# A change to a kernel

A Trainium2 kernel in raw Bass. Each change is traced through the code before it is run; then its result is given, and at the end why.

## The inputs

From the reference program:

~~~python
kernel_name = 'mk_flamingo_gated_d1_seqx_r8_66e871'
~~~

The reference program's inputs, by name, type and shape:

~~~text
x: float32 [8, 256, 128]
ctx_1024: float32 [8, 64, 128]
g_xattn: float32 [1]
g_ffn: float32 [1]
L0_xattn_Wq: float32 [128, 128]
L0_xattn_bq: float32 [128]
L0_xattn_Wk: float32 [128, 128]
L0_xattn_bk: float32 [128]
L0_xattn_Wv: float32 [128, 128]
L0_xattn_bv: float32 [128]
L0_xattn_Wo: float32 [128, 128]
L0_xattn_bo: float32 [128]
L0_ffn_w_router: float32 [128, 8]
L0_ffn_w1: float32 [8, 128, 512]
L0_ffn_b1: float32 [8, 512]
L0_ffn_w2: float32 [8, 512, 128]
L0_ffn_b2: float32 [8, 128]
~~~

## The kernel

This version passes the check below. Parts that the changes do not touch are left out, as marked.

~~~python
import concourse.bass as bass
import numpy as np
from concourse import mybir
from contextlib import ExitStack
F32 = mybir.dt.float32
BF16 = mybir.dt.bfloat16
I32 = mybir.dt.int32
U32 = mybir.dt.uint32
ALU = mybir.AluOpType
ACT = mybir.ActivationFunctionType
AX = mybir.AxisListType
P = 128
B, S, D = 8, 256, 128
N = 64
HEADS = 16
HD = D // HEADS
TOPK = 32
E_N = 8
F = 512
FC = F // P
TILES = B * S // P
PAIRS = HEADS // 2
VW = 2 * HD + 2
SCALE = float(HD) ** -0.5
NEG = -3.0e38
DROP = -float(2 ** 100)
# ... lines 27 to 38 stand in the diff
C_UPTO = C_EDGE + CT
C_UNIT = C_UPTO + E_N * E_N
# ... lines 41 to 47 stand in the diff
        def sb(name, shape, dt=F32):
            return ctx.enter_context(nc.sbuf_tensor(name, shape, dt))
        def ps(name, shape):
            return ctx.enter_context(nc.psum_tensor(name, shape, F32))
        def sem(name):
            return ctx.enter_context(nc.semaphore(name))
# ... lines 54 to 56 left out
        head_mask = const[:, C_HM:C_HM + HEADS]
        iota8 = const[:, C_IOTA:C_IOTA + E_N]
        edges = const[:, C_EDGE:C_EDGE + CT]
        upto_mask = const[:, C_UPTO:C_UPTO + E_N * E_N]
# ... lines 61 to 66 stand in the diff
        wv = sb("wv", [P, D])
        wo = sb("wo", [P, D])
        wr = sb("wr", [P, E_N])
        ctx_t = sb("ctx_t", [P, B, 2, N])
# ... lines 71 to 75 left out
        tg = sb("tg", [P, 2])
# ... lines 77 to 86 left out
        hi = sb("hi", [P, HEADS, HN])
        pairs = sb("pairs", [P, 2, 2 * HEADS, HN])
        rest = sb("rest", [P, 2 * HEADS, HN])
        ranks = sb("ranks", [P, 2 * HEADS, HALF])
        cross = sb("cross", [P, HEADS, HALF])
        limit = sb("limit", [P, HEADS])
# ... lines 93 to 100 stand in the diff
        p_t = sb("p_t", [P, PAIRS, P])
        rden = sb("rden", [P, HEADS])
        cn = sb("cn", [P, D])
        c_t = sb("c_t", [P, P])
        x1_all = sb("x1_all", [P, TILES, D])
        stats2 = sb("stats2", [P, 6])
# ... lines 107 to 112 left out
        idx8 = sb("idx8", [P, 8], U32)
        idxf = sb("idxf", [P, 1])
        dl = sb("dl", [P, 8])
        el = sb("el", [P, 8])
        esum = sb("esum", [P, 1])
        share = sb("share", [P, 1])
        share_all = sb("share_all", [P, TILES])
        chosen = sb("chosen", [P, TILES, E_N], BF16)
        before = sb("before", [P, P], BF16)
# ... lines 122 to 132 left out
        expert_f = sb("expert_f", [1, UNITS])
        expert = sb("expert", [1, CHUNKS, UNITS], I32)
        zeros = sb("zeros", [P, D])
        w_ring = sb("w_ring", [P, sum(RINGS), WW])
# ... lines 137 to 159 stand in the diff
        k_mm, k_ready, kb_zero, kb_ready = sem("k_mm"), sem("k_ready"), sem("kb_zero"), sem("kb_ready")
        v_mm, vb_zero, v_ready = sem("v_mm"), sem("vb_zero"), sem("v_ready")
        st1_raw, st1, var1, rsq1, r1 = sem("st1_raw"), sem("st1"), sem("var1"), sem("rsq1"), sem("r1")
# ... lines 163 to 169 stand in the diff
        pv_mm, rden_ready, cn_ready, c_mm, ct_ready, o_mm = sem("pv_mm"), sem("rden_ready"), sem("cn_ready"), sem("c_mm"), sem("ct_ready"), sem("o_mm")
        x1_ready = sem("x1_ready")
        st2_raw, st2, var2, rsq2, r2 = sem("st2_raw"), sem("st2"), sem("var2"), sem("rsq2"), sem("r2")
        xn2_kept = sem("xn2_kept")
        xn2_ready, x2_mm, x2_ready, l_mm = sem("xn2_ready"), sem("x2_mm"), sem("x2_ready"), sem("l_mm")
        top_ready, dl_ready, el_ready, idx_ready = sem("top_ready"), sem("dl_ready"), sem("el_ready"), sem("idx_ready")
        share_a, idxf_ready, share_ready, chosen_ready = sem("share_a"), sem("idxf_ready"), sem("share_ready"), sem("chosen_ready")
        rank_mm, plan = sem("rank_mm"), sem("plan")
        slot_ready, expert_ready, scattered, cleared = sem("slot_ready"), sem("expert_ready"), sem("scattered"), sem("cleared")
        zeros_set, before_set = sem("zeros_set"), sem("before_set")
        w_in = [sem(f"w_in{i}") for i in range(sum(RINGS))]
        xs_in = [sem(f"xs_in{i}") for i in range(sum(RINGS))]
        xs_mm, xs_ready, h_mm, h_ready, y_mm, y_ready = (sem("xs_mm"), sem("xs_ready"), sem("h_mm"), sem("h_ready"),
                                                        sem("y_mm"), sem("y_ready"))
        y_out, out_ready, stored = sem("y_out"), sem("out_ready"), sem("stored")
        y_in = [[sem(f"y_in{ch}_{tt}") for tt in range(CT)] for ch in range(CHUNKS)]
        block = ctx.enter_context(nc.Block())
        class Unit:
            def __init__(self, chunk, turn, r, even=0):
                self.chunk, self.slot, self.uses = chunk, PLACES[chunk][r], turn + 1
                self.j = turn * RINGS[chunk] + r
                self.n = self.j + chunk * UNITS
                self.par = even if type(turn) is not int else self.n % 2
        def unit(chunk, j):
            return Unit(chunk, j // RINGS[chunk], j % RINGS[chunk])
        def run(step_of, first, last):
# ... lines 196 to 202 stand in the diff
                    for k in range(k, min(a, last)):
                        peeled(k)
                    with eng.Fori(a // 2, b // 2) as i:
                        for par in range(2):
                            cs = range(2 * (par - FIRST_UNITS), 2 * (par - FIRST_UNITS) + 2) if a >= FIRST_UNITS else ()
                            step_of(i * 2 + par, par, None, i,
                                    [Unit(0, i + c // RINGS[0], c % RINGS[0], c % 2) for c in cs])
                    k = b
# ... lines 211 to 226 stand in the diff
            return k is None or k - lag >= n
        @block.sync
        def _(sp):
            sp.dma_start(x_all[:, 0:2, :], t["x"][:, 0:2, :]).then_inc(x_first, 16)
# ... lines 231 to 233 left out
            sp.dma_start(x_all[:, 2:TILES, :], t["x"][:, 2:TILES, :]).then_inc(x_rest, 16)
            sp.wait_ge(zeros_set, 1)
            for ch in range(CHUNKS):
                sp.dma_start(t["xs"][ch].rearrange("(j p) d -> p j d", p=P),
                             zeros[:].unsqueeze(1).to_broadcast([P, UNITS, D])).then_inc(cleared, 16)
# ... lines 239 to 243 left out
            def load_rows(u):
                sp.dma_start(xs_ring[:, u.slot, :], t["xs"][u.chunk][bass.ds(u.j * P, P), :]).then_inc(xs_in[u.slot], 16)
            def first_loads(ch):
                sp.wait_ge(expert_ready, ch + 1)
                for r in range(RINGS[ch]):
                    load_weights(unit(ch, r), unit_expert(unit(ch, r)))
                sp.wait_ge(scattered, 16 * CT * (ch + 1))
                for r in range(RINGS[ch]):
                    load_rows(unit(ch, r))
            def store_then_load(u, ahead):
                if ahead:
# ... lines 255 to 261 stand in the diff
            def stores_and_loads(ch):
                ring = RINGS[ch]
                turns = (UNITS - ring) // ring
                with sp.Fori(0, turns) as i:
# ... lines 266 to 275 stand in the diff
                    sp.wait_ge(out_ready, ch * CT + tt + 2)
                    sp.dma_start(t["out"][:, ch * CT + tt:ch * CT + tt + 2, :], y_back[:, ch, tt:tt + 2, :]).then_inc(stored, 16)
            sp.wait_ge(stored, 16 * TILES // 2)
        @block.gpsimd
        def _(pool):
            nc.gpsimd.memset(zeros[:], 0.0).then_inc(zeros_set, 1)
            nc.gpsimd.memset(ones_row[:], 1.0).then_inc(consts_set, 1)
# ... lines 283 to 294 stand in the diff
                pool.nop(nofuse=True)
                nc.gpsimd.tensor_scalar(r_[:, 2:3], mv_[:, 1:2], EPS, None, ALU.add).then_inc(var_sem, 1)
                pool.wait_ge(var_sem, n + 1)
# ... lines 298 to 300 left out
                nc.gpsimd.tensor_scalar(r_[:, 1:2], mv_[:, 0:1], r_[:, 0:1], -1.0, ALU.mult, ALU.mult).then_inc(r_sem, 1)
            def spread_keys(b):
                nc.gpsimd.tensor_tensor(kb[:, b, :, :], k_t[:, b, :].unsqueeze(1).to_broadcast([P, HEADS, N]),
                                        head_mask.unsqueeze(2).to_broadcast([P, HEADS, N]),
                                        ALU.mult).then_inc(kb_ready, 1)
            def scatter(ch, tiles):
                pool.wait_ge(cleared, 16 * CHUNKS)
                pool.wait_ge(slot_ready, ch + 1)
                pool.wait_ge(xn2_kept, CT * (ch + 1))
                for tt in tiles:
                    nc.gpsimd.indirect_dma_start(
                        t["xs"][ch], bass.IndirectOffsetOnAxis(slot[:, ch, tt:tt + 1], 0),
                        xn2_all[:, ch * CT + tt, :], None).then_inc(scattered, 16)
            def gather(ch):
                pool.wait_ge(y_out, 16 * UNITS * (ch + 1))
                for tt in range(CT):
# ... lines 317 to 326 stand in the diff
                        pool.wait_ge(p_mm, k - 1)
                    nc.gpsimd.tensor_tensor(z_sb[:, par].rearrange("p j (h n) -> p (j h) n", h=2), s_sb[:, par],
                                            row_max[:, par].unsqueeze(2).to_broadcast([P, HEADS, N]),
                                            ALU.subtract).then_inc(z_ready, 1)
# ... lines 331 to 350 left out
        def _(act):
            act.dma_start(wk[:], t["wk"]).then_inc(w_kv, 16)
            act.dma_start(ctx_t[:], t["ctx"]).then_inc(w_kv, 16)
# ... lines 354 to 362 left out
            def norm(xin, r_, out, r_sem, n, out_sem):
                act.wait_ge(r_sem, n + 1)
                nc.scalar.activation(out, xin, ACT.Identity, scale=r_[:, 0:1], bias=r_[:, 1:2]).then_inc(out_sem, 1)
            def unit_rows(u):
                act.wait_ge(xs_mm, u.n + 1)
                act.wait_ge(h_mm, u.n + 1)
                nc.scalar.activation(xs_t[:, u.par, :], ps_xs, ACT.Copy).then_inc(xs_ready, 1)
            def unit_hidden(u):
                act.wait_ge(h_mm, u.n + 3)
                act.wait_ge(y_mm, u.n + 1)
                for c in range(FC):
                    last = nc.scalar.activation(h_t[:, u.par, c, :], ps_h[u.par][:, c, :], ACT.Relu,
                                                bias=w_ring[:, u.slot, 2 * F + c:2 * F + c + 1])
# ... lines 376 to 387 stand in the diff
                    if later(kk, 2, 1):
                        act.wait_ge(xn2_kept, k - 2)
                    norm(x1_all[:, bass.ds(k - 2, 1), :], rstd2, xn2[:, par, :], r2, k - 2, xn2_ready)
                if rou:
                    act.wait_ge(x2_mm, k - 1)
                    nc.scalar.activation(xn2_t[:], ps_x2, ACT.Copy).then_inc(x2_ready, 1)
                if u[0]:
                    unit_hidden(u[0])
                if rou:
                    act.wait_ge(dl_ready, k - 1)
                    nc.scalar.activation(el[:], dl[:], ACT.Exp, accum_out=esum[:]).then_inc(el_ready, 1)
# ... lines 399 to 405 left out
                if has(kk, -1):
                    act.wait_ge(s_mm, k + 2)
                    if later(kk, -1, 2):
                        act.wait_ge(z_ready, k)
                        act.wait_ge(drop_ok, k)
                    nc.scalar.activation(s_sb[:, nxt], ps_s[:], ACT.Copy).then_inc(s_ready, 1)
                if u[0]:
                    unit_out(u[0])
                if att:
# ... lines 415 to 417 left out
                    nc.scalar.activation(c_t[:], ps_c, ACT.Copy).then_inc(ct_ready, 1)
                if has(kk, -2):
                    norm(x_all[:, bass.ds(k + 2, 1), :], rstd[:, par, :], xn[:, par, :], r1, k + 2, xn_ready)
                    act.wait_ge(xt_mm, k + 3)
                    nc.scalar.activation(xn_t[:, par, :], ps_xt, ACT.Copy).then_inc(xt_ready, 1)
# ... lines 423 to 425 left out
                    nc.scalar.activation(q_t[:, par, :], ps_q, ACT.Identity, bias=bq[:]).then_inc(q_ready, 1)
                if has(kk, -1):
                    act.wait_ge(paired, 2 * k + 3)
                    if later(kk, -1, 2):
                        act.wait_ge(removed, 2 * k)
                    nc.scalar.activation(pairs[:, nxt, HEADS:2 * HEADS, :], hi[:], ACT.Copy, scale=-1.0).then_inc(negated, 1)
                if u[1]:
                    unit_hidden(u[1])
                if sel:
# ... lines 435 to 447 stand in the diff
                    for hh in range(2):
                        rows = slice(64 * hh, 64 * hh + 64)
                        src = ps_p[rows, :, :].rearrange("p b (j h d) -> p b j h d", h=2, d=HD)[:, :, :, hh, :]
                        nc.scalar.activation(vb[rows, :, :, hh * HD:hh * HD + HD], src, ACT.Copy).then_inc(v_ready, 1)
                    act.wait_ge(w_late, 64)
                    nc.scalar.activation(tg[:], gates[:], ACT.Tanh).then_inc(gate_ready, 1)
            act.wait_ge(w_kv, 80)
# ... lines 455 to 462 stand in the diff
                src = rest[:] if r else pairs[:, par]
# ... lines 464 to 475 stand in the diff
                with dve.Fori(0, TOPK // 8):
                    dve.drain()
                    for h in range(HEADS):
# ... lines 479 to 485 left out
            def check_ties(k, par, kk):
                if not has(kk, 1):
                    return
# ... lines 489 to 500 stand in the diff
                dve.wait_ge(plan, p0)
                nc.vector.tensor_reduce(n_units[:], full[:], AX.X, ALU.add).then_inc(plan, 1)
                dve.wait_ge(plan, p0 + 1)
                nc.vector.tensor_tensor(upto[:], n_units[:].unsqueeze(1).to_broadcast([P, E_N, E_N]),
                                        upto_mask.rearrange("p (a b) -> p a b", b=E_N), ALU.mult).then_inc(plan, 1)
                dve.wait_ge(plan, p0 + 2)
                nc.vector.tensor_reduce(last_unit[:], upto[:], AX.X, ALU.add).then_inc(plan, 1)
                dve.wait_ge(plan, p0 + 3)
                nc.vector.tensor_tensor(first_unit[:], last_unit[:], n_units[:], ALU.subtract).then_inc(plan, 1)
# ... lines 510 to 516 stand in the diff
                nc.vector.tensor_tensor(past[:], last_unit[0:1, :].unsqueeze(1).to_broadcast([1, UNITS, E_N]),
                                        unit_no[0:1, :].unsqueeze(2).to_broadcast([1, UNITS, E_N]), ALU.is_le).then_inc(plan, 1)
                dve.wait_ge(plan, p0 + 7)
                nc.vector.tensor_copy(slot[:, ch, :], slot_f[:]).then_inc(slot_ready, 1)
                dve.wait_ge(plan, p0 + 8)
                nc.vector.tensor_reduce(expert_f[:], past[:], AX.X, ALU.add).then_inc(plan, 1)
                dve.wait_ge(plan, p0 + 9)
                nc.vector.tensor_scalar(expert[:, ch, :], expert_f[:], float(E_N - 1), None, ALU.min).then_inc(expert_ready, 1)
            def combine(ch):
                for tt in range(CT):
                    tile = ch * CT + tt
                    dve.wait_ge(y_in[ch][tt], 16)
                    nc.vector.scalar_tensor_tensor(y_back[:, ch, tt, :], y_back[:, ch, tt, :], share_all[:, tile:tile + 1],
# ... lines 530 to 568 stand in the diff
                    if kk == 0:
                        dve.wait_ge(x_rest, 16)
                    if later(kk, -2, 2):
# ... lines 572 to 615 stand in the diff
                        dve.wait_ge(gate_ready, 1)
                    x1 = x1_all[:, bass.ds(k - 1, 1), :].rearrange("p a d -> p (a d)")
                    nc.vector.scalar_tensor_tensor(x1, ps_o, tg[:, 0:1],
# ... lines 619 to 642 stand in the diff
            run(step, -2, TILES + 2)(dve)
            dve.wait_ge(chosen_ready, TILES)
            dispatch(1)
            dve.wait_ge(share_ready, TILES)
# ... lines 647 to 649 left out
        def _(pe):
            def unit_rows(u, fronts):
                pe.wait_ge(xs_in[u.slot], u.uses * 16)
                pe.wait_ge(xs_ready, u.n + 2)
                pe.wait_ge(q_ready, fronts)
                nc.tensor.transpose(ps_xs, xs_ring[:, u.slot, :], ident).then_inc(xs_mm, 1)
            def unit_hidden(u):
                pe.wait_ge(w_in[u.slot], u.uses * 16)
                pe.wait_ge(h_ready, u.n + 1)
                pe.wait_ge(xs_ready, u.n + 3)
                for c in range(FC):
                    last = nc.tensor.matmul(ps_h[u.par][:, c, :], w_ring[:, u.slot, c * P:c * P + P],
                                            xs_t[:, u.par, :], start=True, stop=True)
                last.then_inc(h_mm, 1)
            def unit_out(u):
                pe.wait_ge(y_ready, u.n + 1)
                pe.wait_ge(h_ready, u.n + 3)
                y = ps_y[u.par]
                for c in range(FC):
                    nc.tensor.matmul(y, h_t[:, u.par, c, :], w_ring[:, u.slot, F + c * D:F + c * D + D],
                                     start=(c == 0), stop=False)
                nc.tensor.matmul(y, ones_row[:], w_ring[0:1, u.slot, 2 * F + FC:WW], start=False, stop=True).then_inc(y_mm, 1)
# ... lines 672 to 678 stand in the diff
                    left = CT - 1 - tt
                    nc.tensor.matmul(ps_rank[:, tt + 1:CT, :], ones_bf[:],
                                     own[:, tt:tt + 1, :].to_broadcast([P, left, E_N]), start=False, stop=(left == 1))
                for tt in range(CT):
                    last = nc.tensor.matmul(ps_total, ones_bf[:], own[:, tt, :], start=(tt == 0), stop=(tt == CT - 1))
                last.then_inc(rank_mm, 1)
            def step(k, par, kk, half, units):
                nxt = (par + 1) % 2
# ... lines 687 to 696 stand in the diff
                    pe.wait_ge(count_read, k if kk is None or kk <= TILES else TILES)
                    nc.tensor.transpose(ps_x2, xn2[:, par, :], ident).then_inc(x2_mm, 1)
                    pe.wait_ge(x2_ready, k - 1)
# ... lines 700 to 702 left out
                if att:
                    pe.wait_ge(drop_ok, k)
                    pe.wait_ge(z_ready, k)
                    if kk == 1:
                        pe.wait_ge(drop_id_set, 1)
                    pe.wait_ge(s_ready, (k + 1) if kk is None or kk < TILES else TILES)
                    for j in range(PAIRS):
                        nc.tensor.matmul(ps_p[:, j, :], z_sb[:, nxt, j, :], ident, start=True, stop=False, is_transpose=True)
                        last = nc.tensor.matmul(ps_p[:, j, :], drop[:, nxt, 2 * j:2 * j + 2, :].rearrange("p h n -> p (h n)"),
                                                drop_id[:], start=False, stop=True)
                    last.then_inc(p_mm, 1)
# ... lines 714 to 717 left out
                if att:
# ... lines 719 to 721 left out
                    for j in range(PAIRS):
                        last = nc.tensor.matmul(ps_pv[:, j, :], p_t[:, j, :],
# ... lines 724 to 726 left out
                if has(kk, -1):
                    pe.wait_ge(q_ready, k + 2)
                    pe.wait_ge(kb_ready, B if kk is None or kk > 1 else next_batch + 1)
# ... lines 730 to 733 left out
                    for hh in range(2):
                        last = nc.tensor.matmul(ps_s[:, 8 * hh:8 * hh + 8, :], q_t[:, nxt, :],
                                                kb[:, bass.ds(next_batch, 1), 8 * hh:8 * hh + 8, :].rearrange("p a h n -> p (a h n)"),
                                                start=True, stop=True)
                    last.then_inc(s_mm, 1)
# ... lines 739 to 748 left out
                if has(kk, -2):
                    pe.wait_ge(xn_ready, k + 3)
                    if later(kk, -2, 1):
# ... lines 752 to 757 stand in the diff
                        pe.wait_ge(w_q, 32)
                    nc.tensor.matmul(ps_q, wq[:], xn_t[:, par, :], start=True, stop=True).then_inc(q_mm, 1)
                if u[1]:
# ... lines 761 to 778 stand in the diff
                last = nc.tensor.matmul(ps_p[:, b, :], ones_row[:], bv_row[:], start=False, stop=True)
            last.then_inc(v_mm, 1)
# ... lines 781 to 788 stand in the diff
    a = {n: np.asarray(v) for n, v in inputs.items()}
    L = "L0_xattn_"
    M = "L0_ffn_"
# ... lines 792 to 829 left out
~~~

## The check

Each version is built for the chip and then run in the instruction-level simulator with its race detector on. The run must end, and the outputs must be finite and agree with the reference within bounds. A version can fail by a data race, a semaphore race, a deadlock, NaN or inf, wrong values, a read of memory that it has not written, or a refusal by the build. The simulator fills memory that was never written with NaN and refuses most reads of bytes that still belong to an earlier tile.

## Change 1, to the kernel above

~~~diff
--- before.py
+++ after.py
@@ -27,12 +27,14 @@
 HN = N // 2
 HALF = TOPK // 2
 DROPPED = P * HEADS * (N - TOPK)
+REMOVED = P * 2 * HEADS * 8
 EPS = 1e-5
 CHUNKS = 2
 CT = TILES // CHUNKS
 UNITS = CT + E_N - 1
-RINGS = (4, 5)
-PLACES = ((0, 1, 2, 3), (4, 5, 6, 7, 8))
+RINGS = (4, 6)
+PLACES = (range(0, 4), range(4, 10))
+TURN_FIRST = 1
 WW = 2 * F + FC + D
 C_ID, C_HM, C_IOTA = 0, 128, 144
 C_EDGE = C_IOTA + E_N
@@ -41,7 +43,9 @@
 C_BEFORE = C_UNIT + UNITS
 C_W = C_BEFORE + P
 LOOPS = ((4, 8), (10, 14))
+PLANS, PLACED = 10, 6
 FIRST_UNITS = 10
+TILE_UNITS = 2 * (TILES - FIRST_UNITS)
 def build(nc, t):
     ctx = ExitStack()
     with ctx:
@@ -61,6 +65,8 @@
         unit_no = const[:, C_UNIT:C_UNIT + UNITS]
         ones_row = sb("ones_row", [1, P])
         ones_col = sb("ones_col", [P, 1])
+        removed_weight = sb("removed_weight", [P, 1])
+        less_dropped = sb("less_dropped", [1, 1])
         half_neg = sb("half_neg", [P, 1])
         wq = sb("wq", [P, D])
         wk = sb("wk", [P, D])
@@ -93,8 +99,10 @@
         row_max = sb("row_max", [P, 2, HEADS])
         z_sb = sb("z_sb", [P, 2, PAIRS, P])
         drop = sb("drop", [P, 2, HEADS, N], BF16)
-        count = sb("count", [P, 1])
-        count_all = sb("count_all", [1, 1], I32)
+        top_mark = sb("top_mark", [P, 2 * HEADS, HN], BF16)
+        count = sb("count", [P, 3])
+        count_sq = sb("count_sq", [1, 2])
+        count_off = sb("count_off", [1, 1])
         work = sb("work", [P, HEADS, N])
         work8 = sb("work8", [P, HEADS, 8])
         drop_id = sb("drop_id", [P, P], BF16)
@@ -137,23 +145,22 @@
         xs_ring = sb("xs_ring", [P, sum(RINGS), D])
         xs_t = sb("xs_t", [P, 2, P])
         h_t = sb("h_t", [P, 2, FC, P])
-        y_all = sb("y_all", [P, UNITS, D])
+        y_all = sb("y_all", [P, 2 * UNITS, D])
         y_back = sb("y_back", [P, CHUNKS, CT, D])
         ps_s = ps("ps_s", [P, HEADS, N])
         ps_p = ps_s[:].rearrange("p (j h) n -> p j (h n)", h=2)
         ps_h = [ps(f"ps_h{i}", [P, FC, P]) for i in range(2)]
-        ps_y01 = [ps(f"ps_y{i}", [P, 512]) for i in range(2)]
-        ps_y = [b[:, 0:D] for b in ps_y01]
-        ps_rank = ps_y01[0][:, D:D + CT * E_N].rearrange("p (t e) -> p t e", e=E_N)
-        ps_total = ps_y01[0][:, D + CT * E_N:D + (CT + 1) * E_N]
+        ps_y = [ps(f"ps_y{i}", [P, 512])[:, 0:D] for i in range(2)]
         ps_front = ps("ps_front", [P, 512])
         ps_xt, ps_q, ps_xs = ps_front[:, 0:128], ps_front[:, 128:256], ps_front[:, 256:384]
+        ps_rank = ps_front[:, 384:384 + CT * E_N].rearrange("p (t e) -> p t e", e=E_N)
+        ps_total = ps_front[:, 384 + CT * E_N:384 + (CT + 1) * E_N]
         ps_att = ps("ps_att", [P, 512])
         ps_pv = ps_att[:, 0:PAIRS * VW].rearrange("p (j v) -> p j v", v=VW)
         ps_c = ps_x2 = ps_att[:, 144:272]
         ps_o = ps_att[:, 272:400]
         ps_l = ps_att[:, 400:408]
-        ps_count = ps_att[0:1, 408:409]
+        ps_count = ps_att[0:1, 408:410]
         x_first, x_rest = sem("x_first"), sem("x_rest")
         w_q, w_kv, w_late, w_moe, consts_in = sem("w_q"), sem("w_kv"), sem("w_late"), sem("w_moe"), sem("consts_in")
         consts_set, gate_ready = sem("consts_set"), sem("gate_ready")
@@ -163,7 +170,7 @@
         xn_ready, xt_mm, xt_ready, q_mm, q_ready = sem("xn_ready"), sem("xt_mm"), sem("xt_ready"), sem("q_mm"), sem("q_ready")
         s_mm, s_ready = sem("s_mm"), sem("s_ready")
         paired, max_ready, negated = sem("paired"), sem("max_ready"), sem("negated")
-        found, removed = sem("found"), sem("removed")
+        found, marked, penalised, removed = sem("found"), sem("marked"), sem("penalised"), sem("removed")
         crossed, limit_ready, drop_ready, z_ready = sem("crossed"), sem("limit_ready"), sem("drop_ready"), sem("z_ready")
         count_mm, count_read, drop_ok = sem("count_mm"), sem("count_read"), sem("drop_ok")
         drop_id_set, p_mm, pt_ready = sem("drop_id_set"), sem("p_mm"), sem("pt_ready")
@@ -196,7 +203,7 @@
             def go(eng):
                 def peeled(k):
                     j = 2 * (k - FIRST_UNITS)
-                    js = range(j, UNITS if k == TILES + 1 else j + 2) if FIRST_UNITS <= k else ()
+                    js = range(j, j + 2) if FIRST_UNITS <= k < TILES else ()
                     step_of(k, k % 2, k, k // 2, [unit(0, j) for j in js])
                 k = first
                 for a, b in LOOPS:
@@ -211,16 +218,27 @@
                 for k in range(k, last):
                     peeled(k)
             return go
-        def second_chunk(eng, rows, hidden, out):
-            rows(unit(1, 0))
-            rows(unit(1, 1))
-            hidden(unit(1, 0))
-            for j in range(UNITS):
-                if j + 2 < UNITS:
-                    rows(unit(1, j + 2))
-                if j + 1 < UNITS:
-                    hidden(unit(1, j + 1))
-                out(unit(1, j))
+        def units_after(eng, rows, hidden, out):
+            first = [unit(0, j) for j in range(TILE_UNITS, UNITS)] + [unit(1, j) for j in range(TURN_FIRST)]
+            last = [unit(1, j) for j in range(TURN_FIRST + 2 * RINGS[1], UNITS)]
+            def three(u):
+                rows(u[2])
+                hidden(u[1])
+                out(u[0])
+            rows(first[0])
+            rows(first[1])
+            hidden(first[0])
+            ahead = [unit(1, TURN_FIRST + i) for i in range(2)]
+            for i in range(len(first)):
+                three((first + ahead)[i:i + 3])
+            with eng.Fori(0, 2) as i:
+                for r in range(TURN_FIRST, TURN_FIRST + RINGS[1]):
+                    three([Unit(1, i + (r + d) // RINGS[1], (r + d) % RINGS[1], (r + d + UNITS) % 2) for d in range(3)])
+            for i in range(len(last) - 2):
+                three(last[i:i + 3])
+            hidden(last[-1])
+            out(last[-2])
+            out(last[-1])
         def has(k, lag):
             return k is None or 0 <= k - lag < TILES
         def later(k, lag, n):
@@ -255,7 +273,7 @@
                     e = unit_expert(ahead)
                 sp.wait_ge(y_ready, u.n + 3)
                 sp.dma_start(t["ys"][u.chunk][bass.ds(u.j * P, P), :],
-                             y_all[:, bass.ds(u.j, 1), :].rearrange("p a d -> p (a d)")).then_inc(y_out, 16)
+                             y_all[:, bass.ds(u.n, 1), :].rearrange("p a d -> p (a d)")).then_inc(y_out, 16)
                 if ahead:
                     load_weights(ahead, e)
                     load_rows(ahead)
@@ -266,10 +284,11 @@
                     for r in range(ring):
                         store_then_load(Unit(ch, i, r), Unit(ch, i + 1, r))
                 for j in range(turns * ring, UNITS):
+                    if ch == 0 and j == TILE_UNITS:
+                        first_loads(1)
                     store_then_load(unit(ch, j), unit(ch, j + ring) if j + ring < UNITS else None)
             first_loads(0)
             stores_and_loads(0)
-            first_loads(1)
             stores_and_loads(1)
             for ch in range(CHUNKS):
                 for tt in range(0, CT, 2):
@@ -283,12 +302,14 @@
             nc.gpsimd.memset(half_neg[:], -0.5).then_inc(consts_set, 1)
             nc.gpsimd.memset(ones_col[:], 1.0).then_inc(consts_set, 1)
             nc.gpsimd.memset(ones_bf[:], 1.0).then_inc(consts_set, 1)
+            nc.gpsimd.memset(removed_weight[:], DROPPED / REMOVED).then_inc(consts_set, 1)
+            nc.gpsimd.memset(less_dropped[:], -float(DROPPED)).then_inc(consts_set, 1)
             nc.gpsimd.memset(vb[:], 0.0).then_inc(vb_zero, 1)
             pool.wait_ge(vb_zero, 1)
             nc.gpsimd.memset(vb[0:64, :, :, 2 * HD:2 * HD + 1], 1.0).then_inc(vb_zero, 1)
             nc.gpsimd.memset(vb[64:128, :, :, 2 * HD + 1:VW], 1.0).then_inc(vb_zero, 1)
             pool.wait_ge(consts_in, 16)
-            pool.wait_ge(consts_set, 4)
+            pool.wait_ge(consts_set, 6)
             pool.wait_ge(vb_zero, 3)
             def rsqrt(st_sem, var_sem, rsq_sem, r_sem, mv_, r_, n):
                 pool.wait_ge(st_sem, n + 1)
@@ -317,10 +338,20 @@
                     nc.gpsimd.indirect_dma_start(
                         y_back[:, ch, tt, :], None, t["ys"][ch],
                         bass.IndirectOffsetOnAxis(slot[:, ch, tt:tt + 1], 0)).then_inc(y_in[ch][tt], 16)
+            def take_out(k, par, side):
+                rows = slice(side * HEADS, side * HEADS + HEADS)
+                pool.wait_ge(marked, 2 * k + 1 + side)
+                pool.nop(nofuse=True)
+                nc.gpsimd.tensor_scalar(rest[:, rows, :], top_mark[:, rows, :], NEG, None, ALU.mult).then_inc(penalised, 1)
+                pool.wait_ge(penalised, 2 * k + 1 + side)
+                nc.gpsimd.tensor_tensor(rest[:, rows, :], rest[:, rows, :], pairs[:, par, rows, :], ALU.add).then_inc(removed, 1)
             def step(k, par, kk, half, units):
                 if kk == -2:
                     pool.wait_ge(k_ready, 1)
                     spread_keys(0)
+                if has(kk, 0):
+                    take_out(k, par, 0)
+                    take_out(k, par, 1)
                 if has(kk, 0):
                     pool.wait_ge(max_ready, k + 1)
                     if later(kk, 0, 2):
@@ -376,12 +407,12 @@
                 last.then_inc(h_ready, 1)
             def unit_out(u):
                 act.wait_ge(y_mm, u.n + 3)
-                nc.scalar.activation(y_all[:, bass.ds(u.j, 1), :].rearrange("p a d -> p (a d)"), ps_y[u.par], ACT.Copy
+                nc.scalar.activation(y_all[:, bass.ds(u.n, 1), :].rearrange("p a d -> p (a d)"), ps_y[u.par], ACT.Copy
                                      ).then_inc(y_ready, 1)
             def step(k, par, kk, half, units):
                 nxt = (par + 1) % 2
                 sel, att, rou = has(kk, 0), has(kk, 1), has(kk, 2)
-                u = units + [None] * (3 - len(units))
+                u = units or [None, None]
                 if u[0]:
                     unit_rows(u[0])
                 if rou:
@@ -435,13 +466,10 @@
                     act.wait_ge(count_mm, k + 1)
                     if later(kk, 0, 1):
                         act.wait_ge(drop_ok, k)
-                    nc.scalar.activation(count_all[:], ps_count, ACT.Copy).then_inc(count_read, 1)
+                    nc.scalar.activation(count_sq[:], ps_count, ACT.Square, bias=less_dropped[:], accum_out=count_off[:]
+                                         ).then_inc(count_read, 1)
                 if u[1]:
                     unit_out(u[1])
-                if u[2]:
-                    unit_rows(u[2])
-                    unit_hidden(u[2])
-                    unit_out(u[2])
                 if kk == -2:
                     act.wait_ge(v_mm, 1)
                     act.wait_ge(vb_zero, 3)
@@ -455,8 +483,7 @@
             act.wait_ge(k_mm, 1)
             nc.scalar.activation(k_t[:], ps_s[:, 0:8, :], ACT.Identity, bias=bk[:]).then_inc(k_ready, 1)
             run(step, -2, TILES + 2)(act)
-            act.wait_ge(y_out, 16 * UNITS)
-            second_chunk(act, unit_rows, unit_hidden, unit_out)
+            units_after(act, unit_rows, unit_hidden, unit_out)
         @block.vector
         def _(dve):
             def find(k, par, r, side):
@@ -464,12 +491,14 @@
                 for g in range(side * HEADS, side * HEADS + HEADS):
                     last = nc.vector.max(ranks[:, g, 8 * r:8 * r + 8], src[:, g, :])
                 last.then_inc(found, 1)
-            def remove(k, par, side):
+            def mark(k, par, side):
+                rows = slice(side * HEADS, side * HEADS + HEADS)
                 dve.wait_ge(found, 4 * k + 1 + side)
-                dve.nop(nofuse=True)
-                for g in range(side * HEADS, side * HEADS + HEADS):
-                    last = nc.vector.match_replace(rest[:, g, :], ranks[:, g, 0:8], pairs[:, par, g, :], NEG)
-                last.then_inc(removed, 1)
+                if side == 0 and later(k if type(k) is int else None, 0, 1):
+                    dve.wait_ge(count_mm, k)
+                nc.vector.scalar_tensor_tensor(top_mark[:, rows, :], pairs[:, par, rows, :], 0.0,
+                                               ranks[:, rows, 7:8].to_broadcast([P, HEADS, HN]),
+                                               ALU.add, ALU.is_ge, accum_out=count[:, side:side + 1]).then_inc(marked, 1)
             def drop_exactly(par):
                 dve.drain()
                 nc.vector.tensor_copy(work[:], s_sb[:, par])
@@ -489,12 +518,12 @@
                 nxt = (par + 1) % 2
                 dve.wait_ge(count_read, k)
                 dve.nop(nofuse=True)
-                dve.reg_load(left_out, count_all[:])
-                with dve.If_ne(left_out, DROPPED):
+                dve.reg_load(ties, count_off[:].bitcast(I32))
+                with dve.If_ne(ties, 0):
                     drop_exactly(nxt)
                 dve.sem_inc(drop_ok, 1)
             def dispatch(ch):
-                p0 = 10 * ch + 1
+                p0 = PLANS * ch + 1
                 dve.wait_ge(rank_mm, ch + 1)
                 nc.vector.tensor_tensor(full[:], ps_total.unsqueeze(2).to_broadcast([P, E_N, CT]),
                                         edges.unsqueeze(1).to_broadcast([P, E_N, CT]), ALU.is_gt).then_inc(plan, 1)
@@ -510,7 +539,7 @@
                 dve.wait_ge(plan, p0 + 4)
                 nc.vector.scalar_tensor_tensor(place[:], first_unit[:].unsqueeze(1).to_broadcast([P, CT, E_N]), float(P),
                                                ps_rank, ALU.mult, ALU.add).then_inc(plan, 1)
-                dve.wait_ge(plan, p0 + 5)
+                dve.wait_ge(plan, PLANS * ch + PLACED)
                 nc.vector.tensor_tensor(place_own[:], place[:], chosen[:, ch * CT:ch * CT + CT, :], ALU.mult).then_inc(plan, 1)
                 dve.wait_ge(plan, p0 + 6)
                 nc.vector.tensor_reduce(slot_f[:], place_own[:], AX.X, ALU.add).then_inc(plan, 1)
@@ -530,39 +559,27 @@
                                                    x1_all[:, tile, :], ALU.mult, ALU.add).then_inc(out_ready, 1)
             def step(k, par, kk, half, units):
                 nxt = (par + 1) % 2
-                sel, att, rou, fr = has(kk, 0), has(kk, 1), has(kk, 2), has(kk, -2)
+                sel, att, rou, fr, nx = has(kk, 0), has(kk, 1), has(kk, 2), has(kk, -2), has(kk, -1)
                 if sel:
                     dve.wait_ge(paired, 2 * k + 2)
                     dve.nop(nofuse=True)
                     find(k, par, 0, 0)
                 check_ties(k, par, kk)
+                if sel:
+                    mark(k, par, 0)
+                    dve.wait_ge(negated, k + 1)
+                    dve.nop(nofuse=True)
+                    find(k, par, 0, 1)
                 if rou:
                     dve.wait_ge(l_mm, k - 1)
                     dve.nop(nofuse=True)
                     nc.vector.max(top8[:], ps_l).then_inc(top_ready, 1)
+                if sel:
+                    mark(k, par, 1)
+                if rou:
                     dve.wait_ge(top_ready, k - 1)
                     nc.vector.tensor_scalar(dl[:], top8[:], top8[:, 0:1], None, ALU.subtract).then_inc(dl_ready, 1)
                     nc.vector.max_index(idx8[:], top8[:], ps_l).then_inc(idx_ready, 1)
-                if sel:
-                    dve.wait_ge(negated, k + 1)
-                    dve.nop(nofuse=True)
-                    find(k, par, 0, 1)
-                if rou:
-                    dve.wait_ge(idx_ready, k - 1)
-                    nc.vector.tensor_copy(idxf[:], idx8[:, 0:1]).then_inc(idxf_ready, 1)
-                    dve.wait_ge(el_ready, k - 1)
-                    nc.vector.reciprocal(share[:], esum[:]).then_inc(share_a, 1)
-                    dve.wait_ge(idxf_ready, k - 1)
-                    nc.vector.tensor_scalar(chosen[:, bass.ds(k - 2, 1), :].rearrange("p a e -> p (a e)"), iota8, idxf[:],
-                                            None, ALU.is_equal).then_inc(chosen_ready, 1)
-                    dve.wait_ge(share_a, k - 1)
-                    nc.vector.tensor_scalar(share_all[:, bass.ds(k - 2, 1)], share[:], tg[:, 1:2], None, ALU.mult
-                                            ).then_inc(share_ready, 1)
-                if kk == CT + 1:
-                    dispatch(0)
-                if sel:
-                    remove(k, par, 0)
-                    remove(k, par, 1)
                 if fr:
                     if kk == -2:
                         dve.wait_ge(x_first, 16)
@@ -572,44 +589,54 @@
                         dve.wait_ge(r1, k + 1)
                     nc.vector.bn_stats(stats[:, par, :], x_all[:, bass.ds(k + 2, 1), :].rearrange("p a d -> p (a d)")
                                        ).then_inc(st1_raw, 1)
+                if rou:
+                    dve.wait_ge(idx_ready, k - 1)
+                    nc.vector.tensor_copy(idxf[:], idx8[:, 0:1]).then_inc(idxf_ready, 1)
+                if fr:
                     dve.wait_ge(st1_raw, k + 3)
                     dve.nop(nofuse=True)
                     nc.vector.bn_aggr(mv[:, par, :], stats[:, par, :]).then_inc(st1, 1)
+                if rou:
+                    dve.wait_ge(idxf_ready, k - 1)
+                    nc.vector.tensor_scalar(chosen[:, bass.ds(k - 2, 1), :].rearrange("p a e -> p (a e)"), iota8, idxf[:],
+                                            None, ALU.is_equal).then_inc(chosen_ready, 1)
                 if sel:
                     dve.wait_ge(removed, 2 * k + 1)
                     dve.nop(nofuse=True)
                     find(k, par, 1, 0)
+                if rou:
+                    dve.wait_ge(el_ready, k - 1)
+                    nc.vector.reciprocal(share[:], esum[:]).then_inc(share_a, 1)
                 if att:
                     dve.wait_ge(pv_mm, k)
                     den = ps_pv[:, :, 2 * HD:VW]
                     nc.vector.reciprocal(rden[:].rearrange("p (j h) -> p j h", h=2), den).then_inc(rden_ready, 1)
+                if rou:
+                    dve.wait_ge(share_a, k - 1)
+                    nc.vector.tensor_scalar(share_all[:, bass.ds(k - 2, 1)], share[:], tg[:, 1:2], None, ALU.mult
+                                            ).then_inc(share_ready, 1)
+                if att:
                     dve.wait_ge(rden_ready, k)
                     nc.vector.tensor_tensor(cn[:].rearrange("p (j h d) -> p j h d", h=2, d=HD),
                                             ps_pv[:, :, 0:2 * HD].rearrange("p j (h d) -> p j h d", h=2),
                                             rden[:].rearrange("p (j h) -> p j h", h=2).unsqueeze(3).to_broadcast([P, PAIRS, 2, HD]),
                                             ALU.mult).then_inc(cn_ready, 1)
+                if kk == CT + 1:
+                    dispatch(0)
                 if sel:
                     dve.wait_ge(removed, 2 * k + 2)
                     dve.nop(nofuse=True)
                     find(k, par, 1, 1)
-                    dve.wait_ge(found, 4 * k + 4)
-                    nc.vector.scalar_tensor_tensor(cross[:], ranks[:, HEADS:2 * HEADS, :], -1.0, ranks[:, 0:HEADS, :],
-                                                   ALU.mult, ALU.min).then_inc(crossed, 1)
-                if has(kk, -1):
+                if nx:
                     low, high = s_sb[:, nxt, :, 0:HN], s_sb[:, nxt, :, HN:N]
                     dve.wait_ge(s_ready, k + 2)
                     if later(kk, -1, 1):
                         dve.wait_ge(negated, k + 1)
                     nc.vector.tensor_tensor(hi[:], low, high, ALU.max).then_inc(paired, 1)
                 if sel:
-                    dve.wait_ge(crossed, k + 1)
-                    nc.vector.tensor_reduce(limit[:], cross[:], AX.X, ALU.max).then_inc(limit_ready, 1)
-                if has(kk, -1):
-                    nc.vector.tensor_tensor(pairs[:, nxt, 0:HEADS, :], low, high, ALU.min).then_inc(paired, 1)
-                    dve.wait_ge(paired, 2 * k + 3)
-                    if later(kk, -1, 2):
-                        dve.wait_ge(z_ready, k)
-                    nc.vector.tensor_reduce(row_max[:, nxt], hi[:], AX.X, ALU.max).then_inc(max_ready, 1)
+                    dve.wait_ge(found, 4 * k + 4)
+                    nc.vector.scalar_tensor_tensor(cross[:], ranks[:, HEADS:2 * HEADS, :], -1.0, ranks[:, 0:HEADS, :],
+                                                   ALU.mult, ALU.min).then_inc(crossed, 1)
                 if att:
                     dve.wait_ge(o_mm, k)
                     if kk == 1:
@@ -619,24 +646,32 @@
                                                    x_all[:, bass.ds(k - 1, 1), :].rearrange("p a d -> p (a d)"),
                                                    ALU.mult, ALU.add).then_inc(x1_ready, 1)
                 if sel:
+                    dve.wait_ge(crossed, k + 1)
+                    nc.vector.tensor_reduce(limit[:], cross[:], AX.X, ALU.max).then_inc(limit_ready, 1)
+                if att:
+                    dve.wait_ge(x1_ready, k)
+                    dve.nop(nofuse=True)
+                    nc.vector.bn_stats(stats2[:], x1).then_inc(st2_raw, 1)
+                if sel:
                     dve.wait_ge(limit_ready, k + 1)
                     if later(kk, 0, 2):
                         dve.wait_ge(p_mm, k - 1)
-                    if later(kk, 0, 1):
-                        dve.wait_ge(count_mm, k)
                     nc.vector.scalar_tensor_tensor(drop[:, par], s_sb[:, par], 0.0,
                                                    limit[:].unsqueeze(2).to_broadcast([P, HEADS, N]),
-                                                   ALU.add, ALU.is_le, accum_out=count[:]).then_inc(drop_ready, 1)
-                if att:
-                    dve.wait_ge(x1_ready, k)
-                    dve.nop(nofuse=True)
-                    nc.vector.bn_stats(stats2[:], x1).then_inc(st2_raw, 1)
+                                                   ALU.add, ALU.is_le, accum_out=count[:, 2:3]).then_inc(drop_ready, 1)
+                if att:
                     dve.wait_ge(st2_raw, k)
                     if later(kk, 1, 1):
                         dve.wait_ge(r2, k - 1)
                     dve.nop(nofuse=True)
                     nc.vector.bn_aggr(mv2[:], stats2[:]).then_inc(st2, 1)
-            left_out = ctx.enter_context(dve.register("left_out"))
+                if nx:
+                    nc.vector.tensor_tensor(pairs[:, nxt, 0:HEADS, :], low, high, ALU.min).then_inc(paired, 1)
+                    dve.wait_ge(paired, 2 * k + 3)
+                    if later(kk, -1, 2):
+                        dve.wait_ge(z_ready, k)
+                    nc.vector.tensor_reduce(row_max[:, nxt], hi[:], AX.X, ALU.max).then_inc(max_ready, 1)
+            ties = ctx.enter_context(dve.register("ties"))
             dve.wait_ge(consts_in, 16)
             nc.vector.tensor_scalar(drop_id[:], ident, DROP, None, ALU.mult).then_inc(drop_id_set, 1)
             nc.vector.tensor_copy(before[:], const[:, C_BEFORE:C_BEFORE + P]).then_inc(before_set, 1)
@@ -672,7 +707,8 @@
             def rank(ch):
                 pe.wait_ge(chosen_ready, CT * (ch + 1))
                 pe.wait_ge(before_set, 1)
-                pe.wait_ge(y_ready, UNITS * ch + 2)
+                pe.wait_ge(q_ready, min(CT * (ch + 1) + 3, TILES))
+                pe.wait_ge(xs_ready, 2 + ch * TILE_UNITS)
                 own = chosen[:, ch * CT:ch * CT + CT, :]
                 nc.tensor.matmul(ps_rank, before[:], own, start=True, stop=False)
                 for tt in range(CT - 1):
@@ -687,10 +723,8 @@
                 att, rou = has(kk, 1), has(kk, 2)
                 att_batch, next_batch = (half - 1 + par, half + par) if kk is None else ((kk - 1) // 2, (kk + 1) // 2)
                 fronts = k + 2 if kk is None else min(kk + 2, TILES)
-                u = units + [None] * (3 - len(units))
+                u = units or [None, None]
                 if u[0]:
-                    if kk == FIRST_UNITS:
-                        pe.wait_ge(expert_ready, 1)
                     unit_rows(u[0], fronts)
                 if rou:
                     pe.wait_ge(xn2_ready, k - 1)
@@ -752,6 +786,8 @@
                         pe.wait_ge(q_ready, k + 2)
                     if units:
                         pe.wait_ge(xs_ready, units[-1].n + 3)
+                    if kk == CT + 1:
+                        pe.wait_ge(plan, PLACED)
                     nc.tensor.transpose(ps_xt, xn[:, par, :], ident).then_inc(xt_mm, 1)
                     pe.wait_ge(xt_ready, k + 3)
                     if kk == -2:
@@ -761,18 +797,16 @@
                     unit_hidden(u[1])
                 if has(kk, 0):
                     pe.wait_ge(drop_ready, k + 1)
-                    nc.tensor.matmul(ps_count, count[:], ones_col[:], start=True, stop=True).then_inc(count_mm, 1)
+                    nc.tensor.matmul(ps_count[:, 0:1], count[:, 2:3], ones_col[:], start=True, stop=True)
+                    nc.tensor.matmul(ps_count[:, 1:2], count[:, 0:1], removed_weight[:], start=True, stop=False)
+                    nc.tensor.matmul(ps_count[:, 1:2], count[:, 1:2], removed_weight[:], start=False, stop=True).then_inc(count_mm, 1)
                 if u[1]:
                     unit_out(u[1])
-                if u[2]:
-                    unit_rows(u[2], fronts)
-                    unit_hidden(u[2])
-                    unit_out(u[2])
             pe.sem_inc(h_mm, 2)
             pe.sem_inc(y_mm, 2)
             pe.wait_ge(w_kv, 80)
             nc.tensor.matmul(ps_s[:, 0:8, :], wk[:], ctx_t[:, :, 0, :], start=True, stop=True).then_inc(k_mm, 1)
-            pe.wait_ge(consts_set, 4)
+            pe.wait_ge(consts_set, 6)
             pe.wait_ge(k_ready, 1)
             for b in range(B):
                 nc.tensor.matmul(ps_p[:, b, :], ctx_t[:, b, :, :].rearrange("p a n -> p (a n)"), wv[:], start=True, stop=False)
@@ -781,8 +815,8 @@
             pe.wait_ge(consts_in, 16)
             run(step, -2, TILES + 2)(pe)
             rank(1)
-            pe.wait_ge(expert_ready, 2)
-            second_chunk(pe, lambda u: unit_rows(u, TILES), unit_hidden, unit_out)
+            pe.wait_ge(plan, PLANS + PLACED)
+            units_after(pe, lambda u: unit_rows(u, TILES), unit_hidden, unit_out)
 def kernel(**inputs):
     import concourse.bacc as bacc
     from concourse.bass_utils import run_bass_kernel_spmd
~~~

### Trace

1. The hunks in order.
- Constants: REMOVED, RINGS (4, 6), PLACES, TURN_FIRST, PLANS, PLACED, TILE_UNITS.
- SBUF: removed_weight, less_dropped, top_mark and count_sq/count_off are new. count gets 3 columns, y_all gets 30 rows, and w_ring/xs_ring get a tenth slot.
- PSUM: ps_rank/ps_total move from the ps_y0 bank to ps_front 384:456. ps_count gets 2 columns.
- Semaphores: marked and penalised are new; removed now comes from Pool.
- Units: units 12–14 of chunk 0 leave the tile steps, and units_after replaces second_chunk.
- SP: first_loads(1) moves to before the store of unit 12.
- Pool: take_out. ACT: Square into count_off. DVE: mark, and the step is reordered. PE: rank and plan waits, three count matmuls.

2. Space. With rows padded to 32 B and plausible sizes for the left-out tiles, the large items are: kb 32768; w_ring 10·4624 = 46240; y_all 15360; x_all, x1_all, xn2_all, s_sb, pairs, z_sb and y_back at 8192 each; xs_ring 5120; vb 4608; ctx_t, rest, drop, work, p_t and h_t at 4096 each. Everything together is about 212000 B. The Trainium skill's SBUF page gives about 208 KiB usable. That leaves under 1 KB, but some declarations are not printed, so the fit is likely rather than proven. PSUM: ps_s 2 banks, ps_h 2, ps_y 2, ps_front 1, ps_att 1, so 8 of 8.

3. Is the tie test exact? DROPPED = 128·16·32 = 65536; REMOVED = 32768; the weight is 2.0. Without ties each mark counts 16·8 = 128 per partition and side, and 2·128·128·2 = 65536. Square(65536 − 65536) is 0 in both columns, so count_off has bits 0 and `If_ne(ties, 0)` skips. With ties `is_ge` can only mark more, squares cannot cancel, and drop_exactly runs. Exact.

4. Are the count matmuls safe in the ps_att bank? The second has start=True and clears that bank's bits. Column 0 is already finished and never accumulated again; the third, start=False, follows at once on the same columns. As for DVE reads of ps_att: drop_ready k+1 comes after the max on ps_l, the cn ops and the x1 op reading ps_o. ACT's read is followed by `pe.wait_ge(count_read, …)` in rou, and in att by drop_ok k, which DVE gives after count_read k. At k = 1, without rou, drop_ok covers it. less_dropped is read after count_mm, and PE waited for consts_set 6, which matches six memsets. Closed.

5. Can mark overwrite count while PE reads it? Mark side 0 waits `count_mm, k`; side 1 and the drop write follow on DVE. Does PE see both marks? Drop is behind removed 2k+2, which Pool gives after marked 2k+2. Closed.

6. take_out: rest = mark·NEG, then + pairs. An unmarked element gives −0 + pairs, which is exact; a marked one is about −3e38, finite. The Trainium skill warns that consecutive Pool instructions are no barrier between cores; `pool.wait_ge(penalised, 2 * k + 1 + side)` stands between them anyway. Could rest still be read by find(k−1, 1)? Mark waits found 4k+1, which includes all 4k earlier finds. top_mark(k) is written after DVE waited for removed 2k in step k−1. pairs[nxt] is rewritten by ACT after removed 2k, and by DVE after that same wait. Closed.

7. paired: tile k+1 gets max = 2k+3 and min = 2k+4, in that order still. ACT's wait of 2k+3 needs hi only; step k+1 waits 2k+4. hi is rewritten after negated k+1. row_max needs z_ready k, from Pool step k−1. Pool's z in step k needs max_ready k+1, from the end of DVE step k−1. No cycle.

8. A new cycle through Pool? take_out(k, side 1) needs DVE past l_mm k−1. That needs xn2_ready k−1, hence r2 k−1. If Pool makes r2 for tile k−2 in step k−1 there is no cycle; made in step k, behind take_out, it would hang. The Pool call is in left-out lines. st2 for that tile is produced in DVE step k−1, so the first is natural, but this stays open.

9. Rank in ps_front, step 9. PE waits q_ready min(11, 16) = 11, meaning ACT has read ps_q of tile 10. No units run before step 10, so ps_xs is idle. DVE reads ps_total and ps_rank; plan counts full 1, n_units 2, upto 3, last_unit 4, first_unit 5, place 6. Before the next ps_xt transpose PE waits `plan, PLACED` = 6, the last read. The total per dispatch is 10 (place_own 7, slot_f 8, past 9, expert_f 10), so the second needs 16, and PE waits 16 before units_after. xs_ready for rank(1) is 2 + 12 = 14, the twelve tile units done. DVE reaches dispatch(0) needing pv_mm 9, which precedes PE's front part of step 9. The rank(0) call is not printed; with these counts it belongs before that part. Closed on the counts.

10. Units. Steps 10–15 do 0..11. units_after: rows 12, rows 13, hidden 12; then (12,13,14), (13,14,c0), (14,c0,c1), (c0,c1,c2). Fori i=0, r=1 gives (c1,c2,c3); i=1, r=6 gives (c12,c13,c14), with turn 2 slots 0..2. Then hidden c14, out c13, out c14. Every unit gets each part once. Parity (r+d+15)%2 equals n%2, since 6i is even. Uses = turn + 1 matches the six-slot ring: SP loads 0..5, the one Fori trip loads 6..11, and j = 6..8 load 12..14. ACT and PE walk in the same order; rows(12) on PE waits xs_ready 14, and rows(13) waits 15.

11. Does the earlier first_loads(1) hang? It stands before the store of unit 12; units 12–14 were loaded at j = 8..10. It needs expert_ready 2 and scattered 256, which come from dispatch(1) and scatter(1), neither needing unit 12. If Pool issued gather(0) before scatter(1), gather would wait y_out 240, which SP cannot reach. That tail is left out. y_all is indexed by u.n (0..29), so dropping ACT's y_out wait frees no live bytes.

12. Remaining DVE moves: share, idxf and chosen keep their own waits. el_ready is met by ACT after dl_ready, now after mark 1, with no dependence back. check_ties reads count_off after count_read k; ACT rewrites it after drop_ok k. New operands are legal: top_mark is bf16 in SBUF with an fp32 accumulator, and Pool touches only SBUF.

13. No printed line gives a fault. The riskiest new access is DVE's read of ps_rank beside PE's ps_xt in ps_front, closed by `pe.wait_ge(plan, PLACED)`; the reuse of rest is closed by found 4k+1. Residual risk is the unprinted Pool order (a hang) and the thin SBUF slack. The forecast is a pass.

Verdict before the run: it passes the check (chance of passing: 79 in 100).

### Result

The version failed with a semaphore race.

~~~text
SemaphoreRace: SP (I-467) increments semaphore 204:y_out from 240 to 256 and is not ordered after Pool (I-1185)'s wait for it >= 240, which can be met by SP (I-447) (incremented it to 208), SP (I-449) (incremented it to 224), SP (I-451) (incremented it to 240) and also by SP (I-449) (incremented it to 224), SP (I-451) (incremented it to 240) and this update: on hardware the wait may pass after either.
~~~

## Trying a fix

The message concerns `y_out`, which the stores of both chunks raise by 16. Pool's wait (I-1185) for 240 is `16 * UNITS * (ch + 1)` in `gather(0)`. I-447, I-449 and I-451 raise it to 208, 224 and 240: units 12, 13 and 14 of chunk 0. I-467 is the sixteenth store, unit 0 of chunk 1. DMA completions are unordered, so its 16 may replace that of unit 12. Replacing `act.wait_ge(y_out, 16 * UNITS)` with `units_after` removed the order; step 11 weighed only the bytes of `y_all`. Chunk 1's stores must follow chunk 0's completions. ACT cannot wait before `units_after`, which now produces units 12 to 14. SP can, just before `stores_and_loads(1)`. `scattered` keeps its order through `xs_ready` and `rank(1)`; `gather(1)` counts all 480.

~~~diff
--- before.py
+++ after.py
@@ -290,4 +290,5 @@
             first_loads(0)
             stores_and_loads(0)
+            sp.wait_ge(y_out, 16 * UNITS)
             stores_and_loads(1)
             for ch in range(CHUNKS):
~~~

Only the fifteen stores of chunk 0 can bring `y_out` to 240, and SP issues every later store after that wait, so each later increment follows those Pool counted. All fifteen stores are already issued and wait for nothing more, so no cycle arises. `first_loads(1)` stays early, and no space or count changes. A second race hidden in `units_after` or in the unprinted Pool tail remains the risk; a pass is likely. Chance of passing: 85 in 100.

The patched version passed the check.

The pass confirms that the added SP wait removes this race and that no second one was hidden behind it in the simulator; the patched version was not run on a chip. It cures the fault. It gives up an overlap: SP holds chunk 1's first store, and the loads that follow it in program order, until chunk 0's stores have landed. Giving each chunk its own semaphore at the store and in `gather` would be another place to mend.

## Why change 1 failed

The Trainium skill's DMA page gives the rule: DMAs in flight that share a semaphore can let an intermediate threshold pass before all the counted ones have landed. A later increment is safe only behind the wait, or behind the increments it counts.

Before the change, ACT produced no chunk 1 `y_ready` until all of chunk 0's stores had landed. The page reports stale reads measured on trn2. A chip is thus exposed too: the gather may read `ys[0]` rows not yet written. The failing version was not run on a chip here.

The trace in hindsight. Step 11 stopped short: "y_all is indexed by u.n (0..29), so dropping ACT's y_out wait frees no live bytes." That holds for `y_all`, but the deleted wait also ordered the increments of the two chunks.

The trace met the threshold, "gather would wait y_out 240", but only asked whether it could be reached, never which stores could make it up. The printed `.then_inc(y_out, 16)` for both chunks, the wait in `gather` and the deleted ACT line were enough to suspect the race, although the place of Pool's `gather(0)` call is not printed.

Step 13's "No printed line gives a fault" falls with it. The hang feared in steps 8 and 11 did not appear: the patched version leaves the order of Pool's calls alone and passes. The counts in steps 9 and 10 hold on recount.

To carry over. When a change removes a wait that ordered DMAs raising one semaphore, check every remaining intermediate threshold on that semaphore: whether a later DMA's increments can now be in flight and stand in for an earlier one's, as well as which buffer the wait protected.
